# Join stage (attention layer norm, FFN input norm, transposes) merged into the prologue of the second attention's block

A Trainium2 kernel in raw Bass, reviewed for correctness before it was run.

## The reference

~~~python
import numpy as np
import jax
import jax.numpy as jnp
def _softmax(x, axis=-1):
    return jax.nn.softmax(x, axis=axis)
def _gelu(x):
    return jax.nn.gelu(x, approximate=True)
def _silu(x):
    return jax.nn.silu(x)
def _sigmoid(x):
    return jax.nn.sigmoid(x)
def _layernorm(x, axis=-1, eps=1e-05):
    m = jnp.mean(x, axis=axis, keepdims=True)
    v = jnp.var(x, axis=axis, keepdims=True)
    return (x - m) / jnp.sqrt(v + eps)
def _scatter_add(tgt, idx, src, axis=0):
    return tgt.at[idx].add(src)
def _segment_sum(src, seg, n):
    return jax.ops.segment_sum(src, seg, n)
kernel_name = 'mk_sandwich_d1_jaxref_r8_a1e629'
def setup_inputs(seed: int=0):
    np.random.seed(seed)
    _w = jnp.asarray
    def _L0_attn_setup():
        import jax, jax.numpy as jnp
        import numpy as np
        D_MODEL = 256
        N_HEADS = 16
        D_HEAD = D_MODEL // N_HEADS
        key = jax.random.key(seed)
        ks = jax.random.split(key, 5)
        s = 0.02
        return {'x': jax.random.normal(ks[0], (4, 256, D_MODEL), dtype=jnp.float32), 'Wq': jax.random.normal(ks[1], (D_MODEL, D_MODEL), dtype=jnp.float32) * s, 'Wk': jax.random.normal(ks[2], (D_MODEL, D_MODEL), dtype=jnp.float32) * s, 'Wv': jax.random.normal(ks[3], (D_MODEL, D_MODEL), dtype=jnp.float32) * s, 'Wo': jax.random.normal(ks[4], (D_MODEL, D_MODEL), dtype=jnp.float32) * s}
    _L0_attn_in = _L0_attn_setup()
    def _L0_ffn_setup():
        import jax, jax.numpy as jnp
        import numpy as np
        H = 256
        NH = 32
        KVH = 4
        HD = 128
        E = 32
        TOPK = 8
        I = 128
        EPS = 1e-05
        THETA = 10000.0
        def _rmsnorm(x, w, eps=EPS):
            xf = x.astype(jnp.float32)
            var = jnp.mean(xf * xf, axis=-1, keepdims=True)
            return (w * (xf * jax.lax.rsqrt(var + eps))).astype(x.dtype)
        def _rope(x, pos):
            d = x.shape[-1]
            inv_freq = 1.0 / THETA ** (jnp.arange(0, d, 2, dtype=jnp.float32) / d)
            ang = pos.astype(jnp.float32)[:, None] * inv_freq[None, :]
            cos = jnp.cos(ang)[None, :, None, :]
            sin = jnp.sin(ang)[None, :, None, :]
            x1, x2 = jnp.split(x, 2, axis=-1)
            return jnp.concatenate([x1 * cos - x2 * sin, x1 * sin + x2 * cos], axis=-1)
        key = jax.random.key(seed)
        ks = jax.random.split(key, 16)
        s = 0.02
        n = lambda k, shape: jax.random.normal(k, shape, dtype=jnp.float32) * s
        return {'hidden_states': jax.random.normal(ks[0], (1, 64, H), dtype=jnp.float32), 'ln1_w': jnp.ones((H,), jnp.float32), 'ln2_w': jnp.ones((H,), jnp.float32), 'Wq': n(ks[1], (H, NH * HD)), 'Wk': n(ks[2], (H, KVH * HD)), 'Wv': n(ks[3], (H, KVH * HD)), 'Wo': n(ks[4], (NH * HD, H)), 'Wr': n(ks[5], (H, E)), 'expert_bias': jax.random.normal(ks[6], (E,), dtype=jnp.float32) * 0.1, 'Wg': n(ks[7], (E, H, I)), 'Wu': n(ks[8], (E, H, I)), 'Wd': n(ks[9], (E, I, H)), 'Wsg': n(ks[10], (H, I)), 'Wsu': n(ks[11], (H, I)), 'Wsd': n(ks[12], (I, H))}
    _L0_ffn_in = _L0_ffn_setup()
    _d = {'L0_attn_x': _L0_attn_in['x'], 'L0_attn_Wq': _L0_attn_in['Wq'], 'L0_attn_Wk': _L0_attn_in['Wk'], 'L0_attn_Wv': _L0_attn_in['Wv'], 'L0_attn_Wo': _L0_attn_in['Wo'], 'L0_ffn_ln1_w': _L0_ffn_in['ln1_w'], 'L0_ffn_ln2_w': _L0_ffn_in['ln2_w'], 'L0_ffn_Wq': _L0_ffn_in['Wq'], 'L0_ffn_Wk': _L0_ffn_in['Wk'], 'L0_ffn_Wv': _L0_ffn_in['Wv'], 'L0_ffn_Wo': _L0_ffn_in['Wo'], 'L0_ffn_Wr': _L0_ffn_in['Wr'], 'L0_ffn_expert_bias': _L0_ffn_in['expert_bias'], 'L0_ffn_Wg': _L0_ffn_in['Wg'], 'L0_ffn_Wu': _L0_ffn_in['Wu'], 'L0_ffn_Wd': _L0_ffn_in['Wd'], 'L0_ffn_Wsg': _L0_ffn_in['Wsg'], 'L0_ffn_Wsu': _L0_ffn_in['Wsu'], 'L0_ffn_Wsd': _L0_ffn_in['Wsd']}
    _x0 = _d['L0_attn_x']
    _d['L0_attn_x'] = jax.random.normal(jax.random.fold_in(jax.random.key(seed), 1), (4, 256, 256), dtype=_x0.dtype)
    del _x0
    return _d
def reference(L0_attn_x, L0_attn_Wq, L0_attn_Wk, L0_attn_Wv, L0_attn_Wo, L0_ffn_ln1_w, L0_ffn_ln2_w, L0_ffn_Wq, L0_ffn_Wk, L0_ffn_Wv, L0_ffn_Wo, L0_ffn_Wr, L0_ffn_expert_bias, L0_ffn_Wg, L0_ffn_Wu, L0_ffn_Wd, L0_ffn_Wsg, L0_ffn_Wsu, L0_ffn_Wsd):
    def _L0_attn_ref(x, Wq, Wk, Wv, Wo):
        import jax, jax.numpy as jnp
        import numpy as np
        D_MODEL = 256
        N_HEADS = 16
        D_HEAD = D_MODEL // N_HEADS
        B, T, D = x.shape
        H, Dh = (N_HEADS, D_HEAD)
        q = (x @ Wq.T).reshape(B, T, H, Dh).transpose(0, 2, 1, 3)
        k = (x @ Wk.T).reshape(B, T, H, Dh).transpose(0, 2, 1, 3)
        v = (x @ Wv.T).reshape(B, T, H, Dh).transpose(0, 2, 1, 3)
        scale = Dh ** (-0.5)
        scores = jnp.einsum('bhqd,bhkd->bhqk', q, k) * scale
        causal = jnp.tril(jnp.ones((T, T), dtype=bool))
        scores = jnp.where(causal, scores, -jnp.inf)
        attn = jax.nn.softmax(scores, axis=-1)
        out = jnp.einsum('bhqk,bhkd->bhqd', attn, v)
        out = out.transpose(0, 2, 1, 3).reshape(B, T, D)
        return out @ Wo.T
    def _L0_ffn_ref(hidden_states, ln1_w, ln2_w, Wq, Wk, Wv, Wo, Wr, expert_bias, Wg, Wu, Wd, Wsg, Wsu, Wsd):
        import jax, jax.numpy as jnp
        import numpy as np
        H = 256
        NH = 32
        KVH = 4
        HD = 128
        E = 32
        TOPK = 8
        I = 128
        EPS = 1e-05
        THETA = 10000.0
        def _rmsnorm(x, w, eps=EPS):
            xf = x.astype(jnp.float32)
            var = jnp.mean(xf * xf, axis=-1, keepdims=True)
            return (w * (xf * jax.lax.rsqrt(var + eps))).astype(x.dtype)
        def _rope(x, pos):
            d = x.shape[-1]
            inv_freq = 1.0 / THETA ** (jnp.arange(0, d, 2, dtype=jnp.float32) / d)
            ang = pos.astype(jnp.float32)[:, None] * inv_freq[None, :]
            cos = jnp.cos(ang)[None, :, None, :]
            sin = jnp.sin(ang)[None, :, None, :]
            x1, x2 = jnp.split(x, 2, axis=-1)
            return jnp.concatenate([x1 * cos - x2 * sin, x1 * sin + x2 * cos], axis=-1)
        B, S, _ = hidden_states.shape
        resid = hidden_states
        h = _rmsnorm(hidden_states, ln1_w)
        pos = jnp.arange(S)
        q = (h @ Wq).reshape(B, S, NH, HD)
        k = (h @ Wk).reshape(B, S, KVH, HD)
        v = (h @ Wv).reshape(B, S, KVH, HD)
        q = _rope(q, pos)
        k = _rope(k, pos)
        rep = NH // KVH
        k = jnp.repeat(k, rep, axis=2)
        v = jnp.repeat(v, rep, axis=2)
        scores = jnp.einsum('bqhd,bkhd->bhqk', q, k) / jnp.sqrt(jnp.float32(HD))
        causal = jnp.tril(jnp.ones((S, S), dtype=bool))
        scores = jnp.where(causal[None, None], scores, jnp.float32(-1000000000.0))
        attn = jax.nn.softmax(scores, axis=-1)
        o = jnp.einsum('bhqk,bkhd->bqhd', attn, v).reshape(B, S, NH * HD) @ Wo
        x = resid + o
        resid = x
        h = _rmsnorm(x, ln2_w)
        t = h.reshape(-1, H)
        T = t.shape[0]
        router_scores = jax.nn.sigmoid(t @ Wr)
        _, idx = jax.lax.top_k(router_scores + expert_bias[None, :], TOPK)
        w = jnp.take_along_axis(router_scores, idx, axis=1)
        w = w / jnp.sum(w, axis=-1, keepdims=True)
        wfull = jnp.zeros((T, E), jnp.float32).at[jnp.arange(T)[:, None], idx].set(w)
        g = jnp.einsum('th,ehi->tei', t, Wg)
        u = jnp.einsum('th,ehi->tei', t, Wu)
        act = jax.nn.silu(g) * u
        moe = jnp.einsum('tei,te,eih->th', act, wfull, Wd)
        shared = jax.nn.silu(t @ Wsg) * (t @ Wsu) @ Wsd
        return resid + (moe + shared).reshape(B, S, H)
    x = L0_attn_x
    x = x + _layernorm(_L0_attn_ref(_layernorm(x, axis=-1), L0_attn_Wq, L0_attn_Wk, L0_attn_Wv, L0_attn_Wo), axis=-1)
    x = x + _layernorm(_L0_ffn_ref(_layernorm(x, axis=-1), L0_ffn_ln1_w, L0_ffn_ln2_w, L0_ffn_Wq, L0_ffn_Wk, L0_ffn_Wv, L0_ffn_Wo, L0_ffn_Wr, L0_ffn_expert_bias, L0_ffn_Wg, L0_ffn_Wu, L0_ffn_Wd, L0_ffn_Wsg, L0_ffn_Wsu, L0_ffn_Wsd), axis=-1)
    return x
_drawn_inputs = setup_inputs
def setup_inputs(seed=0):
    import zlib
    import numpy as np
    out = dict(_drawn_inputs(seed))
    spreads = {'L0_ffn_ln1_w': (1.0, 0.6), 'L0_ffn_ln2_w': (1.0, 0.6)}
    factors = {'L0_ffn_Wq': 8.0,
     'L0_ffn_Wk': 8.0,
     'L0_ffn_Wr': 8.0,
     'L0_ffn_expert_bias': 8.0,
     'L0_ffn_Wg': 8.0,
     'L0_ffn_Wu': 8.0,
     'L0_ffn_Wd': 8.0,
     'L0_ffn_Wsg': 8.0,
     'L0_ffn_Wsu': 8.0,
     'L0_ffn_Wsd': 8.0}
    for name, (base, spread) in spreads.items():
        noise = np.random.default_rng([zlib.crc32(name.encode()), seed]).standard_normal(out[name].shape)
        drawn = base * np.exp(spread * noise) if base else spread * noise
        out[name] = jnp.asarray(drawn.astype(out[name].dtype))
    for name, factor in factors.items():
        out[name] = (out[name] * factor).astype(out[name].dtype)
    return out
~~~

## The kernel before

This version passed the check below.

Parts that the change does not touch are left out, as marked.

~~~python
from contextlib import ExitStack
import numpy as np
import concourse.bass as bass
from concourse import mybir
F32 = mybir.dt.float32
F32R = mybir.dt.float32r
BF16 = mybir.dt.bfloat16
ALU = mybir.AluOpType
ACT = mybir.ActivationFunctionType
AX = mybir.AxisListType.X
PART = 128
NB, SEQ, D = 4, 256, 256
NC = D // PART
NTT = SEQ // PART
NT = NB * NTT
SLOT = 2 * NC * SEQ
EPS = 1e-5
NEG = -1e30
HPI, PAIRS = 8, 4
PCOLS = PART + SEQ
A_HEADS, A_DH = 16, 16
A_ITS = NB * A_HEADS // HPI
A_QKV = 3 * HPI * A_DH
STACK = 64
KV, DH = 4, 128
B_ITS = NB * KV
B_QKV = HPI * DH + 2 * DH
B_WQ = NC * B_QKV
B_WO = HPI * D
B_W = B_WQ + B_WO
WQUART = B_W // 4
NE, TOPK, FF = 32, 8, 128
EW = 2 * NC * FF + D
def wait(eng, sem, value):
    if isinstance(value, int) and value <= 0:
        return
    eng.wait_ge(sem, value)
def three(nc, out, w_hi, w_lo, m_hi, m_lo, start, stop, skip=False):
    nc.tensor.matmul(out, w_lo, m_hi, start=start, stop=False, skip_group_check=skip)
    nc.tensor.matmul(out, w_hi, m_lo, start=False, stop=False, skip_group_check=skip)
    return nc.tensor.matmul(out, w_hi, m_hi, start=False, stop=stop, skip_group_check=skip)
class Machine:
    def __init__(self, nc, ctx):
        self.nc = nc
        self.ctx = ctx
        self.tag = ""
    def sb(self, name, shape, dt=F32, ctx=None):
        return (ctx or self.ctx).enter_context(self.nc.sbuf_tensor(self.tag + name, shape, dt))
    def sem(self, name, ctx=None):
        return (ctx or self.ctx).enter_context(self.nc.semaphore(self.tag + name))
class Norm:
    LN = (0,)
    RMS = (2,)
    LN_AND_RMS = (0, 1)
    def __init__(self, m, ctx, name, kinds=LN):
        self.m, self.kinds = m, kinds
        K = len(kinds)
# ... lines 58 to 67 left out
    def link(self, instruction):
        self.steps += 1
        instruction.then_inc(self.step, 1)
        return self.steps
    def moments(self, dve, b, tile, arrived=None):
        nc = self.m.nc
        lo, hi = NTT * b, NTT * (b + 1)
# ... lines 75 to 94 left out
        last.then_inc(self.var_ready, 1)
    def roots(self, act, b):
        den = self.den[:, :, NTT * b:NTT * (b + 1)]
        act.wait_ge(self.var_ready, b + 1)
        self.m.nc.scalar.activation(den, den, ACT.Sqrt).then_inc(self.root_ready, 1)
    def factors(self, dve, b):
        nc = self.m.nc
        lo, hi = NTT * b, NTT * (b + 1)
        dve.wait_ge(self.root_ready, b + 1)
        at = self.link(nc.vector.reciprocal(self.factor[:, :, lo:hi], self.den[:, :, lo:hi]))
        dve.wait_ge(self.step, at)
        for i in range(len(self.kinds)):
            last = nc.vector.scalar_tensor_tensor(
                out=self.shift[:, i, lo:hi], in0=self.mv[:, lo:hi, 0], scalar=-1.0,
                in1=self.factor[:, i, lo:hi], op0=ALU.mult, op1=ALU.mult)
        last.then_inc(self.ready, 1)
    def apply(self, act, out, src, t, i=0):
        factor = self.factor[:, i, t:t + 1]
        if t % NTT == 0:
            act.wait_ge(self.ready, t // NTT + 1)
        if self.kinds[i] == 2:
            return self.m.nc.scalar.activation(out, src, ACT.Copy, scale=factor)
        return self.m.nc.scalar.activation(out, src, ACT.Identity, scale=factor,
                                           bias=self.shift[:, i, t:t + 1])
class Turn:
    def __init__(self, m, ctx, name, src, dst, first_bank=0, weight=None):
        self.m, self.src, self.dst, self.weight, self.first_bank = m, src, dst, weight, first_bank
        self.rows_ready = m.sem(name + "_rows_ready", ctx=ctx)
        self.turned = m.sem(name + "_turned", ctx=ctx)
        self.hi_done = m.sem(name + "_hi_done", ctx=ctx)
        self.lo_done = m.sem(name + "_lo_done", ctx=ctx)
    def bank(self, b):
        return self.m.banks[:, self.first_bank + b, :].rearrange("p (c t) -> p c t", c=NC)
    def slot(self, b, part, c):
        at = b * SLOT + part * NC * SEQ + c * SEQ
        return self.dst[:, at:at + SEQ]
    def tensor(self, pe, b):
        nc = self.m.nc
        pe.wait_ge(self.rows_ready, b + 1)
        for t in range(NTT):
            for c in range(NC):
                last = nc.tensor.transpose(self.bank(b)[:, c, t * PART:(t + 1) * PART],
                                           self.src[:, NTT * b + t, c * PART:(c + 1) * PART],
                                           self.m.ident[:])
        last.then_inc(self.turned, 1)
    def scalar(self, act, b):
        nc = self.m.nc
        act.wait_ge(self.turned, b + 1)
        for c in range(NC):
            scale = 1.0 if self.weight is None else self.weight[:, c:c + 1]
            last = nc.scalar.activation(self.slot(b, 0, c), self.bank(b)[:, c, :], ACT.Copy,
                                        scale=scale)
        last.then_inc(self.hi_done, 1)
    def vector(self, dve, b):
        nc = self.m.nc
        dve.wait_ge(self.hi_done, b + 1)
        for c in range(NC):
            scale = 1.0 if self.weight is None else self.weight[:, c:c + 1]
            last = nc.vector.scalar_tensor_tensor(
                out=self.slot(b, 1, c), in0=self.bank(b)[:, c, :], scalar=scale,
                in1=self.slot(b, 0, c).bitcast(F32), op0=ALU.mult, op1=ALU.subtract)
        last.then_inc(self.lo_done, 1)
def pipeline(stages):
    for s in range(NB + max(lag for lag, _ in stages)):
        for lag, stage in stages:
            if 0 <= s - lag < NB:
                stage(s - lag)
def prepare(m, dram):
    nc = m.nc
    m.tag = "pre_"
    with ExitStack() as ctx:
        w_nat = m.sb("w_nat", [PART, 4, NC, D], ctx=ctx)
        norm = Norm(m, ctx, "ln_x")
        turn = Turn(m, ctx, "x", m.rows, m.act_t)
        sem = lambda name: m.sem(name, ctx=ctx)
        x_loaded = [sem(f"x_loaded{t}") for t in range(NT)]
        w_loaded = [sem(f"w_loaded{i}") for i in range(4)]
        tables_loaded = sem("tables_loaded")
        zeroed, const_ready = sem("zeroed"), sem("const_ready")
        w_turned, w_hi, w_lo = sem("w_turned"), sem("w_hi"), sem("w_lo")
        block = ctx.enter_context(nc.Block())
        def w_bank(i):
            return (m.qt_ps, m.pj_ps)[i % 2][:].rearrange("p (c n) -> p c n", c=NC)
        def w_slot(i, part):
            if i == 3:
                at = part * NC * D
                return m.a_wo[:, at:at + NC * D].rearrange("p (c n) -> p c n", c=NC)
            at = part * 2 * NC * A_QKV
            half = m.a_wqkv[:, at:at + 2 * NC * A_QKV]
            return half.rearrange("p (g c n) -> p c g n", g=2, c=NC)[:, :, :, i * PART:(i + 1) * PART]
        @block.sync
        def _(sp):
            x = dram["x"].rearrange("b (t p) d -> p (b t) d", p=PART)
            for t in range(NT):
                sp.dma_start(m.x[:, t, :], x[:, t, :]).then_inc(x_loaded[t], 16)
            sp.dma_start(m.rope[:], dram["rope"]).then_inc(tables_loaded, 16)
            for i, name in enumerate(("ln1_w", "ln2_w")):
                sp.dma_start(m.lnw[:, i, :], dram[name].rearrange("(c p) -> p c", p=PART),
                             allow_slow_non_contiguous=True).then_inc(tables_loaded, 16)
            for dst, src in group_weights(m, dram, 0):
                sp.dma_start(dst, src).then_inc(tables_loaded, 16)
            sp.wait_ge(tables_loaded, 16 * (3 + W_DMAS))
        @block.gpsimd
        def _(pool):
            for buf in (m.ident, m.ident16, m.mask):
                nc.gpsimd.memset(buf[:], 0.0).then_inc(zeroed, 1)
            pool.wait_ge(zeroed, 3)
            for buf in (m.ident, m.ident16):
                nc.gpsimd.affine_select(out=buf[:], in_=buf[:], compare_op=ALU.not_equal, fill=1.0,
                                        base=0, pattern=[[-1, PART]],
                                        channel_multiplier=1).then_inc(const_ready, 1)
            nc.gpsimd.affine_select(out=m.mask[:], in_=m.mask[:], compare_op=ALU.is_ge, fill=NEG,
                                    base=0, pattern=[[-1, PART]],
                                    channel_multiplier=1).then_inc(const_ready, 1)
            nc.gpsimd.memset(m.b_w[:, 2 * B_W:4 * B_W].bitcast(F32), 0.0)
            nc.gpsimd.memset(m.q_stack[:].bitcast(F32), 0.0)
            nc.gpsimd.memset(m.acc[:], 0.0)
        def pe_weights(pe, i):
            if i == 0:
# ... lines 214 to 234 left out
        def act_rows(act, b):
            for t in range(NTT * b, NTT * (b + 1)):
                last = norm.apply(act, m.rows[:, t, :], m.x[:, t, :], t)
            last.then_inc(turn.rows_ready, 1)
        @block.scalar
        def _(act):
# ... lines 241 to 255 left out
        def _(dve):
            arrived = lambda t: dve.wait_ge(x_loaded[t], 16)
            pipeline(((0, lambda b: norm.moments(dve, b, lambda t: m.x[:, t, :], arrived)),
                      (1, lambda b: turn.vector(dve, b)), (0, lambda b: norm.factors(dve, b)),
                      (0, lambda i: dve_weights(dve, i))))
class Attention:
    DRAIN = 5
    ITS = UNITS = 0
    UNROLL = 1
    LATE_NEXT = False
    QUERIES_LATE = None
    POOL_NORMALISES = False
    def __init__(self, m, ctx, tag):
        self.m, self.ctx = m, ctx
        m.tag = tag
# ... lines 271 to 305 left out
    COPIED = 3
# ... lines 307 to 337 left out
    def stage(self, it, p, lag):
        P = PAIRS * it + p - lag
# ... lines 340 to 449 left out
    def dve_add(self, dve, it):
        into = self.m.acc[:, bass.ds(self.batch(it) * (NTT * D), NTT * D)]
        wait(dve, self.w_done, self.projected(it))
        wait(dve, self.y_added, it)
        self.m.nc.vector.tensor_tensor(into, self.m.y_ps[:], into, ALU.add).then_inc(self.y_added, 1)
    def slot_dve(self, dve, it, p, units=True):
        if now := self.stage(it, p, 0):
# ... lines 457 to 475 left out
        if p == 0 and not (isinstance(it, int) and it < 2):
            self.dve_add(dve, it - 2)
    def run(self, eng, slot, middles):
        for it in range(2):
            for p in range(PAIRS):
# ... lines 481 to 493 left out
class AttentionA(Attention):
    ITS, UNITS = A_ITS, 4
    LATE_NEXT = True
    UNROLL = 2
    POOL_NORMALISES = True
    schedule = ((), (0,), (1,), (2, 3))
    def __init__(self, m, ctx):
        super().__init__(m, ctx, "a_")
        sb, sem = self.sb, self.sem
# ... lines 503 to 527 left out
    def weights(self, part, c, group):
        at = part * 2 * NC * A_QKV + c * A_QKV
        return self.m.a_wqkv[:, bass.ds(group * (NC * A_QKV) + at, A_QKV)]
    def pe_unit(self, pe, it, u):
        nc, m = self.m.nc, self.m
        n = self.UNITS * it + u
# ... lines 534 to 646 left out
    def stack_views(self, it, u):
# ... lines 648 to 652 left out
        return heads(q, HPI), heads(k, HPI), v, qs, ks
    def act_unit(self, act, it, u):
        nc, m = self.m.nc, self.m
        n = self.UNITS * it + u
        wait(act, self.unit_full, n + 1)
        if u < NTT:
            wait(act, self.qt_full, PAIRS * (it - 1))
            wait(act, self.unit_free, self.UNITS * it)
            q, k, _, qs, ks = self.stack_views(it, u)
            for src, dst in ((q, qs[:, :, 0:2, :]), (k, ks[:, :, 0:3:2, :])):
# ... lines 663 to 665 left out
        else:
# ... lines 667 to 670 left out
            act.sem_inc(self.unit_free, 1)
    def dve_unit(self, dve, it, u):
        if u >= NTT:
            return
# ... lines 675 to 684 left out
    def build(self, dram):
# ... lines 686 to 689 left out
        def _(sp):
            def load(it, b):
                if not isinstance(it, int):
                    sp.wait_ge(self.unit_full, self.UNITS * (it - 1) + NTT)
                sp.dma_start(self.src_t[:].bitcast(F32), self.m.act_t[:, bass.ds(b * SLOT, SLOT)].bitcast(F32),
                             ).then_inc(self.src_loaded, 16)
# ... lines 696 to 717 left out
        def _(act):
# ... lines 719 to 721 left out
            for u in range(NTT):
                split_weights(u)
                self.act_unit(act, 0, u)
            self.act_queries(act, 0, 0, 0)
            for u in range(NTT, self.UNITS):
                split_weights(u)
                self.act_unit(act, 0, u)
            self.run(act, self.slot_act, middles)
        @block.vector
        def _(dve):
            for u in range(self.UNITS):
                self.dve_unit(dve, 0, u)
            self.run(dve, self.slot_dve, middles)
W_DMAS = 4
# ... lines 736 to 745 left out
class AttentionB(Attention):
    ITS, UNITS = B_ITS, 7
    KV0, KV1, Q00, Q01, KT, Q10, Q11 = range(7)
    schedule = ((KV0, KV1), (Q00, Q01), (KT,), (Q10, Q11))
    Q_OF = {Q00: (0, 0), Q01: (0, 1), Q10: (1, 0), Q11: (1, 1)}
    KV_OF = {KV0: 0, KV1: 1}
    ROT = {KV0: 0, KV1: 1, Q00: 2, Q01: 3, Q10: 4, Q11: 5}
    NROT = len(ROT)
    def __init__(self, m, ctx):
        super().__init__(m, ctx, "b_")
        sb, sem = self.sb, self.sem
        self.w, self.w_raw = m.b_w, m.b_w_raw
        self.raw = sb("raw", [PART, 2, 4 * DH])
        self.cos_part = sb("cos_part", [PART, 2, 4 * DH])
        self.sin_part = sb("sin_part", [PART, 2, 4 * DH])
        self.q_row = sb("q_row", [PART, 2, NTT, 4 * DH])
        self.k_row = sb("k_row", [PART, NTT, DH])
        self.v_row = sb("v_row", [PART, 2 * NTT * DH])
        self.kt = sb("kt", [PART, 2 * 2 * SEQ], F32R)
        self.v = sb("v", [PART, 2, NTT, DH], F32R)
        self.ot = sb("ot", [PART, 2, 2, 2 * SEQ], F32R)
        self.w_loaded = sem("w_loaded")
        self.w_hi = sem("w_hi")
        self.w_ready = sem("w_ready")
        self.raw_ready = sem("raw_ready")
        self.cos_ready = sem("cos_ready")
        self.sin_ready = sem("sin_ready")
        self.rotated = sem("rotated")
        self.kt_hi = sem("kt_hi")
    @staticmethod
    def batch(it):
        return it % NB
    @staticmethod
    def projected(it):
        return PAIRS * (it + 1)
    def w_at(self, it, part, offset, n):
        group = it // NB
        return self.w[:, bass.ds((group % 2) * (2 * B_W) + (part * B_W + offset), n)]
    def pe_unit(self, pe, it, u):
        nc, m = self.m.nc, self.m
        n = self.UNITS * it + u
        if u == self.KT:
            wait(pe, self.rotated, self.NROT * it + self.ROT[self.KV1] + 1)
            wait(pe, self.unit_free, n)
            for t in range(NTT):
                last = nc.tensor.transpose(m.pj_ps[:, t * PART:(t + 1) * PART], self.k_row[:, t, :],
                                           m.ident[:])
            last.then_inc(self.unit_full, 1)
            return
        self.wait_src(pe, it)
        wait(pe, self.w_ready, 4 * (it // NB) + 3)
        wait(pe, self.unit_free, n)
        if u in self.Q_OF:
            half, t = self.Q_OF[u]
            col, width = half * 4 * DH, 4 * DH
        else:
            t = self.KV_OF[u]
# ... lines 803 to 808 left out
    def pe_queries_t(self, pe, it, p, P):
        nc, m = self.m.nc, self.m
        half = p // 2
        unit = self.Q01 if half == 0 else self.Q11
        wait(pe, self.rotated, self.NROT * it + self.ROT[unit] + 1)
        wait(pe, self.qt_ready, P)
        for h in range(2):
            head = 2 * (p % 2) + h
            for t in range(NTT):
                at = h * SEQ + t * PART
                last = nc.tensor.transpose(m.qt_ps[:, at:at + PART],
                                           self.q_row[:, half, t, head * DH:(head + 1) * DH], m.ident[:])
        last.then_inc(self.qt_full, 1)
# ... lines 822 to 886 left out
    def dve_queries(self, dve, it, p, P):
        wait(dve, self.qt_hi, P + 1)
        self.m.nc.vector.tensor_tensor(self.qt[:, p % 2, 1, :], self.m.qt_ps[:],
                                       self.qt[:, p % 2, 0, :].bitcast(F32),
                                       ALU.subtract).then_inc(self.qt_ready, 1)
    def act_unit(self, act, it, u):
        nc, m = self.m.nc, self.m
        wait(act, self.unit_full, self.UNITS * it + u + 1)
        if u == self.KT:
            wait(act, self.s_full, 2 * PAIRS * (it - 1))
# ... lines 897 to 909 left out
        act.sem_inc(self.unit_free, 1)
    def dve_unit(self, dve, it, u):
        nc, m = self.m.nc, self.m
        if u == self.KT:
# ... lines 914 to 923 left out
        out, x, factor = self.rotation(u, self.cos_part, 0)
        nc.vector.tensor_tensor(out, x, factor, ALU.mult).then_inc(self.cos_ready, 1)
    def rotation(self, u, product, kind):
        par = self.ROT[u] % 2
# ... lines 928 to 936 left out
    def pool_unit(self, pool, it, u):
# ... lines 938 to 944 left out
        out, x, factor = self.rotation(u, self.sin_part, 1)
        nc.gpsimd.tensor_tensor(out, x, factor, ALU.mult).then_inc(self.sin_ready, 1)
        wait(pool, self.cos_ready, r + 1)
        wait(pool, self.sin_ready, r + 1)
# ... lines 949 to 952 left out
        else:
            t = self.KV_OF[u]
            wait(pool, self.unit_full, self.UNITS * (it - 1) + self.KT + 1)
            out, n = self.k_row[:, t, :], DH
        nc.gpsimd.tensor_tensor(out, self.cos_part[:, par, 0:n], self.sin_part[:, par, 0:n],
                                ALU.add).then_inc(self.rotated, 1)
    def quarter(self, it, part=None):
        q = (it % NB) * WQUART
        if part is None:
            return self.w_raw[:, bass.ds(q, WQUART)]
        group = it // NB + 1
# ... lines 964 to 970 left out
    def slot_pool(self, pool, it, p, units=True):
        if not self.stage(it, p, 0):
            return
        if units:
            for u in self.schedule[p]:
                self.pool_unit(pool, it + 1, u)
        if p == PAIRS - 2 and self.more_weights(it):
            wait(pool, self.w_hi, it + 1)
            self.m.nc.gpsimd.tensor_tensor(self.quarter(it, 1), self.quarter(it),
                                           self.quarter(it, 0).bitcast(F32),
                                           ALU.subtract).then_inc(self.w_ready, 1)
    def more_weights(self, it):
        return it < B_ITS - NB if isinstance(it, int) else self.splitting
    def build(self, dram):
        nc, m = self.m.nc, self.m
        middles = ((2, self.ITS - NB), (self.ITS - NB, self.ITS - 1))
        block = self.ctx.enter_context(nc.Block())
        @block.sync
        def _(sp):
            def load_weights(g):
                wait(sp, self.w_ready, 4 * g)
                for dst, src in group_weights(m, dram, g):
                    sp.dma_start(dst, src).then_inc(self.w_loaded, 16)
            def load_batch(it, b):
                if not (isinstance(it, int) and it == self.COPIED):
                    sp.wait_ge(self.unit_full, self.UNITS * it)
                sp.dma_start(self.src_t[:].bitcast(F32), m.act_t[:, b * SLOT:(b + 1) * SLOT].bitcast(F32),
                             ).then_inc(self.src_loaded, 16)
            load_weights(1)
            load_batch(3, 3)
            with sp.Fori(1, KV - 1) as g:
                load_batch(NB * g, 0)
                load_batch(NB * g + 1, 1)
                load_weights(g + 1)
                load_batch(NB * g + 2, 2)
                load_batch(NB * g + 3, 3)
            for b in range(NB):
                load_batch(NB * (KV - 1) + b, b)
            sp.wait_ge(self.src_loaded, 16 * (self.ITS - self.COPIED))
        @block.gpsimd
        def _(pool):
            pool.sem_inc(self.w_ready, 4)
            for u in range(self.UNITS):
                self.pool_unit(pool, 0, u)
            self.run(pool, self.slot_pool, middles)
        @block.tensor
        def _(pe):
            for u in range(self.UNITS):
                self.pe_unit(pe, 0, u)
            self.pe_queries_t(pe, 0, 0, 0)
            self.run(pe, self.slot_pe, middles)
        @block.scalar
        def _(act):
            for u in range(self.UNITS):
                self.act_unit(act, 0, u)
            self.act_queries(act, 0, 0, 0)
            self.run(act, self.slot_act, middles)
        @block.vector
        def _(dve):
            for u in range(self.UNITS):
                self.dve_unit(dve, 0, u)
            self.dve_queries(dve, 0, 0, 0)
            self.run(dve, self.slot_dve, middles)
def join(m):
    nc = m.nc
    m.tag = "join_"
    with ExitStack() as ctx:
        norm_a = Norm(m, ctx, "ln_a")
        norm_f = Norm(m, ctx, "ln_f", Norm.LN_AND_RMS)
        turn = Turn(m, ctx, "h", m.rows, m.act_t, weight=m.lnw[:, 0, :])
        acc = m.acc[:].rearrange("p (t d) -> p t d", t=NT)
        attn_ready = m.sem("attn_ready", ctx=ctx)
        x1_ready = m.sem("x1_ready", ctx=ctx)
        block = ctx.enter_context(nc.Block())
        @block.vector
        def _(dve):
            def arrived(t):
                dve.wait_ge(x1_ready, t // NTT + 1)
            pipeline(((0, lambda b: norm_a.moments(dve, b, lambda t: acc[:, t, :])),
                      (1, lambda b: norm_f.moments(dve, b, lambda t: m.x[:, t, :], arrived)),
                      (0, lambda b: norm_a.factors(dve, b)),
                      (2, lambda b: turn.vector(dve, b)),
                      (1, lambda b: norm_f.factors(dve, b))))
        @block.scalar
        def _(act):
            def attention(b):
                for t in range(NTT * b, NTT * (b + 1)):
                    last = norm_a.apply(act, m.rows[:, t, :], acc[:, t, :], t)
                last.then_inc(attn_ready, 1)
            def ffn_input(b):
                for i, out in ((1, m.rows), (0, acc)):
                    for t in range(NTT * b, NTT * (b + 1)):
                        last = norm_f.apply(act, out[:, t, :], m.x[:, t, :], t, i)
                    if i == 1:
                        last.then_inc(turn.rows_ready, 1)
            pipeline(((0, lambda b: norm_a.roots(act, b)), (1, lambda b: norm_f.roots(act, b)),
                      (0, attention), (2, lambda b: turn.scalar(act, b)), (1, ffn_input)))
        @block.gpsimd
        def _(pool):
            for b in range(NB):
                pool.wait_ge(attn_ready, b + 1)
                rows = slice(NTT * b, NTT * (b + 1))
                nc.gpsimd.tensor_tensor(m.x[:, rows, :], m.x[:, rows, :], m.rows[:, rows, :],
                                        ALU.add).then_inc(x1_ready, 1)
        @block.tensor
        def _(pe):
            for b in range(NB):
                turn.tensor(pe, b)
def experts(m, dram):
    nc = m.nc
    m.tag = "moe_"
    half = NT * PART // 2
    steps = 2 * (NE + 1)
    with ExitStack() as ctx:
        sb = lambda name, shape, dt=F32: m.sb(name, shape, dt, ctx=ctx)
        sem = lambda name: m.sem(name, ctx=ctx)
        wr_raw = sb("wr_raw", [PART, NC, NE])
        wr = sb("wr", [PART, 2, NC, NE], F32R)
        bias = sb("bias", [PART, NE])
        score = sb("score", [PART, NT, NE])
        biased = sb("biased", [PART, NT, NE])
        best = sb("best", [PART, NT, TOPK])
        struck = sb("struck", [PART, NT, NE])
        gate = sb("gate", [PART, NT, NE])
        gsum = sb("gsum", [PART, NT])
        gate_t = sb("gate_t", [NE, NT * PART])
        w_raw = [sb(f"w_raw{i}", [PART, EW]) for i in range(2)]
        w = [sb(f"w{i}", [PART, 2, EW], F32R) for i in range(2)]
        share = [sb(f"share{i}", [PART, NT * PART]) for i in range(2)]
        silu = [sb(f"silu{i}", [PART, half]) for i in range(2)]
        scaled = [sb(f"scaled{i}", [PART, half]) for i in range(2)]
        hidden = [sb(f"hidden{i}", [PART, half]) for i in range(2)]
        hid = [sb(f"hid{i}", [PART, 2, half], F32R) for i in range(2)]
        norm = Norm(m, ctx, "rms", Norm.RMS)
        turn = Turn(m, ctx, "h", m.rows, m.act_t, first_bank=4, weight=m.lnw[:, 1, :])
        final = Norm(m, ctx, "ln_o")
        wr_loaded, wr_hi, wr_ready = sem("wr_loaded"), sem("wr_hi"), sem("wr_ready")
        routed, sigmoid_done, route = sem("routed"), sem("sigmoid_done"), sem("route")
# ... lines 1109 to 1125 left out
        out_done = sem("out_done")
        acc = m.acc[:].rearrange("p (t d) -> p t d", t=NT)
        gu = [[m.banks[:, 2 * i + j, :] for j in range(2)] for i in range(2)]
        sums = m.banks[:, 4:8, :].rearrange("p k (a d) -> p (k a) d", a=2)
        act_b = m.act_t[:].rearrange("p (b n) -> p b n", b=NB)
        UP = 2 * NC * FF
        def tokens(part, c, t):
# ... lines 1133 to 1150 left out
        def _(sp):
# ... lines 1152 to 1172 left out
            for b in range(NB):
# ... lines 1174 to 1177 left out
                sp.dma_start(dram["out"].rearrange("b (t p) d -> b p t d", p=PART)[b],
                             m.rows[:, NTT * b:NTT * (b + 1), :]).then_inc(out_done, 16)
            sp.wait_ge(out_done, 16 * NB)
        def pe_up(pe, e, n, par):
            H = 2 * e + n
# ... lines 1183 to 1191 left out
        def pe_down(pe, e, n, par, first=False, end=False):
            H = 2 * e + n
# ... lines 1194 to 1202 left out
        def _(pe):
            def router(b):
                if b == 0:
                    pe.wait_ge(wr_ready, 1)
                pe.wait_ge(turn.lo_done, b + 1)
                for t in range(NTT * b, NTT * (b + 1)):
                    for c in range(NC):
# ... lines 1210 to 1243 left out
        def act_silu(act, e, n):
            H = 2 * e + n
# ... lines 1246 to 1248 left out
        def act_hidden(act, e, n):
            H = 2 * e + n
# ... lines 1251 to 1262 left out
        def _(act):
# ... lines 1264 to 1268 left out
            nc.scalar.activation(wr[:, 0, :, :], wr_raw[:], ACT.Copy).then_inc(wr_hi, 1)
            def rows(b):
                for t in range(NTT * b, NTT * (b + 1)):
                    last = norm.apply(act, m.rows[:, t, :], acc[:, t, :], t)
                last.then_inc(turn.rows_ready, 1)
            pipeline(((0, lambda b: b and norm.roots(act, b)), (1, lambda b: turn.scalar(act, b)),
                      (0, rows)))
# ... lines 1276 to 1308 left out
        def pool_scale(pool, e, n, par):
            H = 2 * e + n
            wait(pool, silu_done, H + 1)
            wait(pool, hidden_done, H - 1)
            nc.gpsimd.tensor_tensor(scaled[n][:], silu[n][:], share[par][:, n * half:(n + 1) * half],
                                    ALU.mult).then_inc(scaled_done, 1)
        def pool_expert(pool, e, par, k, more=True):
            wait(pool, share_loaded[par], 16 * k)
# ... lines 1317 to 1322 left out
        def _(pool):
            nc.gpsimd.memset(share[0][:], 1.0).then_inc(ones_ready, 1)
            pool_split_up(pool, 0, 0)
            pool_split_down(pool, 0, 0)
# ... lines 1327 to 1335 left out
            for b in range(NB - 1):
                pool.wait_ge(ln_done, b + 1)
                rows = slice(NTT * b, NTT * (b + 1))
                nc.gpsimd.tensor_tensor(m.rows[:, rows, :], m.rows[:, rows, :], m.x[:, rows, :],
                                        ALU.add).then_inc(added, 1)
        def dve_hidden(dve, e, n):
            H = 2 * e + n
            wait(dve, scaled_done, H + 1)
            wait(dve, hid_ready, H - 1)
            nc.vector.tensor_tensor(hidden[n][:], gu[n][1], scaled[n][:], ALU.mult).then_inc(hidden_done, 1)
        def dve_split(dve, e, n):
            H = 2 * e + n
# ... lines 1348 to 1355 left out
        def dve_route(dve):
# ... lines 1357 to 1379 left out
            nc.vector.tensor_tensor(gate[:], gate[:], gsum[:].unsqueeze(2).to_broadcast([PART, NT, NE]),
                                    ALU.mult).then_inc(gates_ready, 1)
        @block.vector
        def _(dve):
            norm.moments(dve, 0, lambda t: acc[:, t, :])
            dve.wait_ge(wr_hi, 1)
            nc.vector.tensor_tensor(wr[:, 1, :, :], wr_raw[:], wr[:, 0, :, :].bitcast(F32),
                                    ALU.subtract).then_inc(wr_ready, 1)
            pipeline(((0, lambda b: b and norm.moments(dve, b, lambda t: acc[:, t, :])),
                      (1, lambda b: turn.vector(dve, b)), (0, lambda b: norm.factors(dve, b))))
            dve_route(dve)
            dve_hidden(dve, 0, 0)
            dve_hidden(dve, 0, 1)
            dve_split(dve, 0, 0)
            with dve.Fori(1, NE + 1) as e:
                dve_expert(dve, e)
            dve_split(dve, NE, 1)
            def total(b):
                dve.wait_ge(down_done, steps - 1 if b < NB // 2 else steps)
                rows = slice(NTT * b, NTT * (b + 1))
                nc.vector.tensor_tensor(acc[:, rows, :], sums[:, rows, :], acc[:, rows, :],
                                        ALU.add).then_inc(ended, 1)
            def arrived(t):
                dve.wait_ge(ended, t // NTT + 1)
            pipeline(((0, total), (1, lambda b: final.factors(dve, b)),
                      (0, lambda b: final.moments(dve, b, lambda t: acc[:, t, :], arrived))))
            dve.wait_ge(ln_done, NB)
            rows = slice(NTT * (NB - 1), NT)
            nc.vector.tensor_tensor(m.rows[:, rows, :], m.rows[:, rows, :], m.x[:, rows, :],
                                    ALU.add).then_inc(last_added, 1)
def program(nc, dram):
    with ExitStack() as ctx:
        m = Machine(nc, ctx)
        m.banks = ctx.enter_context(nc.psum_tensor("banks", [PART, 8, 512], F32))
        m.s_ps = m.banks[:, 0:2, :]
        m.pt_ps = m.banks[:, 2:4, :].rearrange("p k n -> p (k n)")
        m.qt_ps, m.pj_ps, m.o_ps, m.y_ps = (m.banks[:, 4 + i, :] for i in range(4))
        m.ident = m.sb("ident", [PART, PART])
        m.ident16 = m.sb("ident16", [PART, PART], BF16)
        m.mask = m.sb("mask", [PART, PART], BF16)
        m.rope = m.sb("rope_sb", [PART, 4, NTT, DH])
        m.lnw = m.sb("lnw", [PART, 2, NC])
        m.x = m.sb("x", [PART, NT, D])
        m.acc = m.sb("acc", [PART, NT * D])
        m.act_t = m.sb("act_t", [PART, NB * SLOT], F32R)
        weights = ctx.enter_context(ExitStack())
        m.b_w = m.sb("b_w", [PART, 2 * 2 * B_W], F32R, ctx=weights)
        m.b_w_raw = m.sb("b_w_raw", [PART, B_W], ctx=weights)
        with ExitStack() as early:
            m.rows = m.sb("rows1", [PART, NT, D], ctx=early)
            m.a_wqkv = m.sb("a_wqkv", [PART, 2 * 2 * NC * A_QKV], F32R, ctx=early)
            m.a_wo = m.sb("a_wo", [PART, 2 * NC * D], F32R, ctx=early)
            m.q_stack = m.sb("a_q_stack", [PART, 2 * NTT * HPI * PART], F32R, ctx=early)
            prepare(m, dram)
            with ExitStack() as stage:
                AttentionA(m, stage).build(dram)
            join(m)
        with ExitStack() as stage:
            AttentionB(m, stage).build(dram)
        weights.close()
        with ExitStack() as late:
            m.tag = ""
            m.rows = m.sb("rows2", [PART, NT, D], ctx=late)
            experts(m, dram)
_NAMES = {
    "x": "L0_attn_x", "a_wq": "L0_attn_Wq", "a_wk": "L0_attn_Wk", "a_wv": "L0_attn_Wv",
    "a_wo": "L0_attn_Wo", "ln1_w": "L0_ffn_ln1_w", "ln2_w": "L0_ffn_ln2_w", "b_wq": "L0_ffn_Wq",
    "b_wk": "L0_ffn_Wk", "b_wv": "L0_ffn_Wv", "b_wo": "L0_ffn_Wo", "wr": "L0_ffn_Wr",
    "expert_bias": "L0_ffn_expert_bias", "wg": "L0_ffn_Wg", "wu": "L0_ffn_Wu", "wd": "L0_ffn_Wd",
    "wsg": "L0_ffn_Wsg", "wsu": "L0_ffn_Wsu", "wsd": "L0_ffn_Wsd",
}
def rope_tables():
    freq = (np.float32(1.0) / np.float32(10000.0) ** (np.arange(0, DH, 2, dtype=np.float32) / np.float32(DH)))
    angle = (np.arange(SEQ, dtype=np.float32)[:, None] * freq[None, :]).astype(np.float64)
    cos, sin = np.cos(angle), np.sin(angle)
    tables = np.stack([np.concatenate([cos, cos], 1), np.concatenate([-sin, sin], 1)])
    both = np.concatenate([tables / np.sqrt(float(DH)), tables]).astype(np.float32)
    return np.ascontiguousarray(both.reshape(4, NTT, PART, DH).transpose(2, 0, 1, 3))
def kernel(**inputs):
    import concourse.bacc as bacc
    from concourse.bass_utils import run_bass_kernel_spmd
    nc = bacc.Bacc("TRN2", target_bir_lowering=False, num_devices=1)
    arrays, dram = {}, {}
    for name, source in _NAMES.items():
        a = np.ascontiguousarray(inputs[source])
        arrays["in_" + name] = a
        dram[name] = nc.dram_tensor("in_" + name, a.shape, F32, kind="ExternalInput").ap()
    arrays["rope"] = rope_tables()
    dram["rope"] = nc.dram_tensor("rope", arrays["rope"].shape, F32, kind="ExternalInput").ap()
    dram["gates"] = nc.dram_tensor("gates", (NE, NT * PART), F32, kind="Internal").ap()
    dram["out"] = nc.dram_tensor("out", (NB, SEQ, D), F32, kind="ExternalOutput").ap()
# ... lines 1471 to 1474 left out
~~~

## The change

The separate `join(m)` block between the two attention layers is removed, and its work runs at the head of `AttentionB`'s block, so that the first projection units overlap the later batches' norms and transposes. A `Join` class hands VectorE, ScalarE and GpSimd their lists of pipeline stages, and `pipeline` gains a `between` hook that runs iteration 0's units at steps 3, 4 and 5 on ScalarE and VectorE. The normalised rows live in the still unused `prob` buffer. The residual copy of the normalised input moves from ScalarE to GpSimd, and ScalarE now produces a batch's rows before it evacuates the transposes of the batch before it.

~~~diff
--- before.py
+++ after.py
@@ -153,13 +153,15 @@
             last = nc.vector.scalar_tensor_tensor(
                 out=self.slot(b, 1, c), in0=self.bank(b)[:, c, :], scalar=scale,
                 in1=self.slot(b, 0, c).bitcast(F32), op0=ALU.mult, op1=ALU.subtract)
         last.then_inc(self.lo_done, 1)
-def pipeline(stages):
+def pipeline(stages, between=None):
     for s in range(NB + max(lag for lag, _ in stages)):
         for lag, stage in stages:
             if 0 <= s - lag < NB:
                 stage(s - lag)
+        if between:
+            between(s)
 def prepare(m, dram):
     nc = m.nc
     m.tag = "pre_"
     with ExitStack() as ctx:
@@ -771,8 +773,11 @@
         self.cos_ready = sem("cos_ready")
         self.sin_ready = sem("sin_ready")
         self.rotated = sem("rotated")
         self.kt_hi = sem("kt_hi")
+        rows = self.prob[:].rearrange("p a h n -> p (a h n)")[:, 0:NT * D]
+        self.join = Join(m, ctx, rows.rearrange("p (t d) -> p t d", t=NT))
+    BEHIND_STEP = {3: (KV0, KV1), 4: (Q00, Q01), 5: (KT, Q10, Q11)}
     @staticmethod
     def batch(it):
         return it % NB
     @staticmethod
@@ -996,8 +1001,9 @@
                     sp.wait_ge(self.unit_full, self.UNITS * it)
                 sp.dma_start(self.src_t[:].bitcast(F32), m.act_t[:, b * SLOT:(b + 1) * SLOT].bitcast(F32),
                              ).then_inc(self.src_loaded, 16)
             load_weights(1)
+            sp.wait_ge(self.join.turn.lo_done, NB)
             load_batch(3, 3)
             with sp.Fori(1, KV - 1) as g:
                 load_batch(NB * g, 0)
                 load_batch(NB * g + 1, 1)
@@ -1009,74 +1015,87 @@
             sp.wait_ge(self.src_loaded, 16 * (self.ITS - self.COPIED))
         @block.gpsimd
         def _(pool):
             pool.sem_inc(self.w_ready, 4)
+            pipeline(self.join.gpsimd(pool))
             for u in range(self.UNITS):
                 self.pool_unit(pool, 0, u)
             self.run(pool, self.slot_pool, middles)
+        def behind(eng, unit):
+            def work(s):
+                for u in self.BEHIND_STEP.get(s, ()):
+                    unit(eng, 0, u)
+            return work
         @block.tensor
         def _(pe):
-            for u in range(self.UNITS):
-                self.pe_unit(pe, 0, u)
+            turn = self.join.turn
+            turn.tensor(pe, 0)
+            turn.tensor(pe, 1)
+            pe.wait_ge(turn.lo_done, 1)
+            for s in (3, 4, 5):
+                for u in self.BEHIND_STEP[s]:
+                    self.pe_unit(pe, 0, u)
+                if s < 5:
+                    turn.tensor(pe, s - 1)
             self.pe_queries_t(pe, 0, 0, 0)
+            pe.wait_ge(turn.lo_done, NB)
             self.run(pe, self.slot_pe, middles)
         @block.scalar
         def _(act):
-            for u in range(self.UNITS):
-                self.act_unit(act, 0, u)
+            pipeline(self.join.scalar(act), behind(act, self.act_unit))
             self.act_queries(act, 0, 0, 0)
             self.run(act, self.slot_act, middles)
         @block.vector
         def _(dve):
-            for u in range(self.UNITS):
-                self.dve_unit(dve, 0, u)
+            pipeline(self.join.vector(dve), behind(dve, self.dve_unit))
             self.dve_queries(dve, 0, 0, 0)
+            dve.wait_ge(self.join.f_ready, NB)
             self.run(dve, self.slot_dve, middles)
-def join(m):
-    nc = m.nc
-    m.tag = "join_"
-    with ExitStack() as ctx:
-        norm_a = Norm(m, ctx, "ln_a")
-        norm_f = Norm(m, ctx, "ln_f", Norm.LN_AND_RMS)
-        turn = Turn(m, ctx, "h", m.rows, m.act_t, weight=m.lnw[:, 0, :])
-        acc = m.acc[:].rearrange("p (t d) -> p t d", t=NT)
-        attn_ready = m.sem("attn_ready", ctx=ctx)
-        x1_ready = m.sem("x1_ready", ctx=ctx)
-        block = ctx.enter_context(nc.Block())
-        @block.vector
-        def _(dve):
-            def arrived(t):
-                dve.wait_ge(x1_ready, t // NTT + 1)
-            pipeline(((0, lambda b: norm_a.moments(dve, b, lambda t: acc[:, t, :])),
-                      (1, lambda b: norm_f.moments(dve, b, lambda t: m.x[:, t, :], arrived)),
-                      (0, lambda b: norm_a.factors(dve, b)),
-                      (2, lambda b: turn.vector(dve, b)),
-                      (1, lambda b: norm_f.factors(dve, b))))
-        @block.scalar
-        def _(act):
-            def attention(b):
-                for t in range(NTT * b, NTT * (b + 1)):
-                    last = norm_a.apply(act, m.rows[:, t, :], acc[:, t, :], t)
-                last.then_inc(attn_ready, 1)
-            def ffn_input(b):
-                for i, out in ((1, m.rows), (0, acc)):
-                    for t in range(NTT * b, NTT * (b + 1)):
-                        last = norm_f.apply(act, out[:, t, :], m.x[:, t, :], t, i)
-                    if i == 1:
-                        last.then_inc(turn.rows_ready, 1)
-            pipeline(((0, lambda b: norm_a.roots(act, b)), (1, lambda b: norm_f.roots(act, b)),
-                      (0, attention), (2, lambda b: turn.scalar(act, b)), (1, ffn_input)))
-        @block.gpsimd
-        def _(pool):
-            for b in range(NB):
-                pool.wait_ge(attn_ready, b + 1)
-                rows = slice(NTT * b, NTT * (b + 1))
-                nc.gpsimd.tensor_tensor(m.x[:, rows, :], m.x[:, rows, :], m.rows[:, rows, :],
-                                        ALU.add).then_inc(x1_ready, 1)
-        @block.tensor
-        def _(pe):
-            for b in range(NB):
-                turn.tensor(pe, b)
+class Join:
+    def __init__(self, m, ctx, rows):
+        self.m, self.rows = m, rows
+        self.norm_a = Norm(m, ctx, "ln_a")
+        self.norm_f = Norm(m, ctx, "ln_f", Norm.LN_AND_RMS)
+        self.turn = Turn(m, ctx, "h", rows, m.act_t, weight=m.lnw[:, 0, :])
+        self.acc = m.acc[:].rearrange("p (t d) -> p t d", t=NT)
+        self.attn_ready = m.sem("attn_ready", ctx=ctx)
+        self.x1_ready = m.sem("x1_ready", ctx=ctx)
+        self.f_ready = m.sem("f_ready", ctx=ctx)
+    def vector(self, dve):
+        x, acc, norm_a, norm_f = self.m.x, self.acc, self.norm_a, self.norm_f
+        def arrived(t):
+            dve.wait_ge(self.x1_ready, t // NTT + 1)
+        return ((0, lambda b: norm_a.moments(dve, b, lambda t: acc[:, t, :])),
+                (1, lambda b: norm_f.moments(dve, b, lambda t: x[:, t, :], arrived)),
+                (0, lambda b: norm_a.factors(dve, b)),
+                (2, lambda b: self.turn.vector(dve, b)),
+                (1, lambda b: norm_f.factors(dve, b)))
+    def scalar(self, act):
+        def attention(b):
+            for t in range(NTT * b, NTT * (b + 1)):
+                last = self.norm_a.apply(act, self.rows[:, t, :], self.acc[:, t, :], t)
+            last.then_inc(self.attn_ready, 1)
+        def ffn_input(b):
+            for t in range(NTT * b, NTT * (b + 1)):
+                last = self.norm_f.apply(act, self.rows[:, t, :], self.m.x[:, t, :], t, 1)
+            last.then_inc(self.turn.rows_ready, 1)
+        return ((0, lambda b: self.norm_a.roots(act, b)), (1, lambda b: self.norm_f.roots(act, b)),
+                (0, attention), (1, ffn_input), (2, lambda b: self.turn.scalar(act, b)))
+    def gpsimd(self, pool):
+        m, nc, norm = self.m, self.m.nc, self.norm_f
+        def add(b):
+            pool.wait_ge(self.attn_ready, b + 1)
+            rows = slice(NTT * b, NTT * (b + 1))
+            nc.gpsimd.tensor_tensor(m.x[:, rows, :], m.x[:, rows, :], self.rows[:, rows, :],
+                                    ALU.add).then_inc(self.x1_ready, 1)
+        def residual(b):
+            pool.wait_ge(norm.ready, b + 1)
+            for t in range(NTT * b, NTT * (b + 1)):
+                last = nc.gpsimd.tensor_scalar(self.acc[:, t, :], m.x[:, t, :],
+                                               norm.factor[:, 0, t:t + 1], norm.shift[:, 0, t:t + 1],
+                                               ALU.mult, ALU.add)
+            last.then_inc(self.f_ready, 1)
+        return ((0, add), (1, residual))
 def experts(m, dram):
     nc = m.nc
     m.tag = "moe_"
     half = NT * PART // 2
@@ -1432,9 +1451,8 @@
             m.q_stack = m.sb("a_q_stack", [PART, 2 * NTT * HPI * PART], F32R, ctx=early)
             prepare(m, dram)
             with ExitStack() as stage:
                 AttentionA(m, stage).build(dram)
-            join(m)
         with ExitStack() as stage:
             AttentionB(m, stage).build(dram)
         weights.close()
         with ExitStack() as late:
~~~

## The check

The check is the build for the chip, then a run in the instruction-level simulator with its race detector on. The run must end, and the outputs must be finite and agree with the reference within bounds. The ways it can end:

A. it passes
B. a data race: two accesses to the same memory (SBUF, PSUM or DRAM) that nothing orders, a PSUM bank conflict among them
C. a semaphore race: a wait that different increments can meet, or an increment or clear that is not ordered with a wait and can change what the wait sees
D. deadlock or hang: instructions wait on each other for ever, whether the build finds the cycle, the simulator stops, or the run times out
E. NaN or inf turns up in an output or on the way
F. wrong values: finite, but they differ from the reference by more than the check allows
G. a read of memory that was never written or still holds another tile's data, or an access out of bounds
H. the build refuses the kernel: no space, an operand or instruction that the hardware rules do not allow, or a check of the builder such as low-precision accumulation
I. the chip stops the program with an error

## The review, before the run

**Cross-engine order in the new pipeline (least trusted).** Every engine runs its list in order and blocks at its waits, so the lists of ScalarE and VectorE must agree at each step `s`.

VectorE's list is `norm_a.moments` (lag 0), `norm_f.moments` (1), `norm_a.factors` (0), `turn.vector` (2), `norm_f.factors` (1). This is the old order.

ScalarE's old list ended `(0, attention), (2, turn.scalar), (1, ffn_input)`. The new one ends `(0, attention), (1, ffn_input), (2, turn.scalar)`, so the last two are swapped.

- s=0: `roots_a(0)`, `factors_a(0)`, `attention(0)` and Pool `add(0)` all complete.
- s=1: VectorE runs `moments_a(1)`, `moments_f(0)`, `factors_a(1)` and `factors_f(0)`, and `norm_f.ready` becomes 1. ScalarE runs `roots_a(1)`, `roots_f(0)` and `attention(1)`. Then `ffn_input(0)` needs `ready` ≥ 1 and passes. No lag-2 stage runs yet. PE runs `turn.tensor(0)`, and `turned` becomes 1.
- s=2, VectorE: `moments_a(2)`, `moments_f(1)` and `factors_a(2)` pass. `turn.vector(0)` then stops at `dve.wait_ge(self.hi_done, b + 1)`, which needs 1. `norm_f.factors(1)` stands behind it.
- s=2, ScalarE: `roots_a(2)`, `roots_f(1)` and `attention(2)` pass. `ffn_input(1)` then starts at t=2. `if t % NTT == 0: act.wait_ge(self.ready, t // NTT + 1)` asks for `norm_f.ready` ≥ 2. `turn.scalar(0)` stands behind it.

In the code shown, `hi_done` is raised only by `turn.scalar`, and a Norm's `ready` only by `factors`, once per batch. VectorE therefore waits for ScalarE's `turn.scalar(0)`, while ScalarE waits for VectorE's `norm_f.factors(1)`. Each increment lies behind the other engine's wait. The values stay at `hi_done` = 0 and `norm_f.ready` = 1 for ever.

The other engines cannot break the cycle. PE stops in `turn.tensor(1)` on `rows_ready` ≥ 2. Pool stops first in `residual(1)` on `ready` ≥ 2. SP stops on `lo_done` ≥ 4. The old order escaped because `turn.scalar(0)` came first and released VectorE.

**Work that runs before the stop.**
- `rows` (in `prob`): `attention(b)` writes and Pool `add(b)` reads. `ffn_input(b)` overwrites only after `x1_ready`, `norm_f.moments` and `norm_f.ready`. Ordered.
- `m.x`: Pool adds after `attn_ready`. VectorE reads after `x1_ready`, and ScalarE after `ready`. Ordered.
- `m.acc`: Pool's `residual(b)` overwrites after `norm_f.ready`, which follows both readers of that batch. Ordered.

**Later parts, if the cycle were removed.**
- PSUM: the turns use banks 0 to 3, the prologue's projections and query transposes use banks 5 and 4, and `pe.wait_ge(turn.lo_done, NB)` guards the first scores in banks 0 and 1. Safe.
- `act_t`: PE waits `lo_done` ≥ 1 before iteration 0. SP waits `lo_done` ≥ `NB` before `load_batch(3, 3)`. Safe.
- `prob`: PE's `lo_done` wait precedes the first scores, so the probabilities cannot overwrite rows still to be transposed. Safe.
- `acc`: VectorE waits `f_ready` ≥ `NB` before `run`, and that semaphore has four increments. Safe.
- Units at steps 3, 4 and 5: PE issues KV0 and KV1 before `turn.tensor(2)`, and ScalarE reaches them at s=3 before it needs `turned` ≥ 3. Consistent.
- Pool reaches its units after `residual(3)`, which needs `norm_f.ready` = 4. VectorE produces that at s=4, before its Q units wait on `rotated`. Consistent.

**Build.** `Join` is resolved at call time, and the `b_` tag keeps its names distinct. The declarations of `prob` and of Norm's tensors are hidden. The rows need 2048 fp32 elements per partition. Pool's `tensor_scalar` touches SBUF only. Numerics are unchanged apart from the engine that forms the residual.

Chances: A 2%, B 2%, C 1%, D 91%, E 0.5%, F 1%, G 0.5%, H 1.5%, I 0.5%.

Forecast: D.

## The result

The version deadlocked.

~~~text
DeadlockException: Deadlock detected!
simulate(): machine quiescent with 45 timeline(s) still parked — deadlock:
  core 0 I-2838: parked on SemWait { wait: SyncWait { sync_type: semaphore, id: 194, ant_name: Some("b_h_lo_done"), wait_mode: sem_ge_imm, wait_value: Some(4), wait_reg: None }, receive_overhead_ns: 0 }
  core 0 I-2915: parked on SemWait { wait: SyncWait { sync_type: semaphore, id: 190, ant_name: Some("b_ln_f_ready"), wait_mode: sem_ge_imm, wait_value: Some(2), wait_reg: None }, receive_overhead_ns: 35 }
  core 0 I-2916: parked on DeviceAcquire { device: Engine { engine: Pool, component: WAIT_STAGE }, role: OTHER, parts: DeviceParts { mask: 65535, mode: 0 } }
  core 0 I-2918: parked on DeviceAcquire { device: Engine { engine: Pool, component: WAIT_STAGE }, role: OTHER, parts: DeviceParts { mask: 65535, mode: 0 } }
  core 0 I-2920: parked on DeviceAcquire { device: Engine { engine: Pool, component: WAIT_STAGE }, role: OTHER, parts: DeviceParts { mask: 65535, mode: 0 } }
  core 0 I-2921: parked on DeviceAcquire { device: Engine { engine: Pool, component: WAIT_STAGE }, role: OTHER, parts: DeviceParts { mask: 65535, mode: 0 } }
  core 0 I-2923: parked on DeviceAcquire { device: Engine { engine: Pool, component: WAIT_STAGE }, role: OTHER, parts: DeviceParts { mask: 65535, mode: 0 } }
  core 0 I-2924: parked on DeviceAcquire { device: Engine { engine: Pool, component: WAIT_STAGE }, role: OTHER, parts: DeviceParts { mask: 65535, mode: 0 } }
  core 0 I-2926: parked on DeviceAcquire { device: Engine { engine: Pool, component: WAIT_STAGE }, role: OTHER, parts: DeviceParts { mask: 65535, mode: 0 } }
  core 0 I-2928: parked on DeviceAcquire { device: Engine { engine: Pool, component: WAIT_STAGE }, role: OTHER, parts: DeviceParts { mask: 65535, mode: 0 } }
  core 0 I-3239: parked on DeviceAcquire { device: Engine { engine: PE, component: WAIT_STAGE }, role: OTHER, parts: DeviceParts { mask: 65535, mode: 0 } }
  core 0 I-3239: parked on SemWait { wait: SyncWait { sync_type: semaphore, id: 191, ant_name: Some("b_h_rows_ready"), wait_mode: sem_ge_imm, wait_value: Some(2), wait_reg: None }, receive_overhead_ns: 29 }
  core 0 I-3240: parked on DeviceAcquire { device: Engine { engine: PE, component: WAIT_STAGE }, role: OTHER, parts: DeviceParts { mask: 65535, mode: 0 } }
  core 0 I-3241: parked on DeviceAcquire { device: Engine { engine: PE, component: WAIT_STAGE }, role: OTHER, parts: DeviceParts { mask: 65535, mode: 0 } }
  core 0 I-3242: parked on DeviceAcquire { device: Engine { engine: PE, component: WAIT_STAGE }, role: OTHER, parts: DeviceParts { mask: 65535, mode: 0 } }
[cut]
~~~

## The repair

A later version passed the same check. Against the failing version:

~~~diff
--- before.py
+++ after.py
@@ -1061,20 +1061,20 @@
         self.x1_ready = m.sem("x1_ready", ctx=ctx)
         self.f_ready = m.sem("f_ready", ctx=ctx)
     def vector(self, dve):
         x, acc, norm_a, norm_f = self.m.x, self.acc, self.norm_a, self.norm_f
         def arrived(t):
             dve.wait_ge(self.x1_ready, t // NTT + 1)
         return ((0, lambda b: norm_a.moments(dve, b, lambda t: acc[:, t, :])),
                 (1, lambda b: norm_f.moments(dve, b, lambda t: x[:, t, :], arrived)),
                 (0, lambda b: norm_a.factors(dve, b)),
-                (2, lambda b: self.turn.vector(dve, b)),
-                (1, lambda b: norm_f.factors(dve, b)))
+                (1, lambda b: norm_f.factors(dve, b)),
+                (2, lambda b: self.turn.vector(dve, b)))
     def scalar(self, act):
         def attention(b):
             for t in range(NTT * b, NTT * (b + 1)):
                 last = self.norm_a.apply(act, self.rows[:, t, :], self.acc[:, t, :], t)
             last.then_inc(self.attn_ready, 1)
         def ffn_input(b):
             for t in range(NTT * b, NTT * (b + 1)):
                 last = self.norm_f.apply(act, self.rows[:, t, :], self.m.x[:, t, :], t, 1)
             last.then_inc(self.turn.rows_ready, 1)
~~~

## Why

The fault is a disagreement between the stage orders of ScalarE and VectorE in the `Join` class. Each engine runs its own list in order and stops at the first wait that is not met.

**The two orders.** ScalarE's list ends `(0, attention), (1, ffn_input), (2, lambda b: self.turn.scalar(act, b))`. VectorE's list ends with `self.turn.vector(dve, b)` at lag 2 and then `norm_f.factors(dve, b)` at lag 1. The old ScalarE list had `turn.scalar` before `ffn_input`; the change swapped these two and left VectorE's order alone.

**Up to s=1.** No lag-2 stage runs yet. VectorE runs `norm_f.factors(0)`, so `norm_f.ready` is 1. `ffn_input(0)` asks for 1 and passes.

**At s=2, code order on each engine.**
- ScalarE: `ffn_input(1)` stands before `turn.scalar(0)`. Its first tile is t=2, so `act.wait_ge(self.ready, t // NTT + 1)` asks for 2.
- VectorE: `turn.vector(0)` stands before `norm_f.factors(1)`. It opens with `dve.wait_ge(self.hi_done, b + 1)`, which asks for 1.

ScalarE's waiter needs `norm_f.factors(1)`, which stands behind VectorE's waiter. VectorE's waiter needs `turn.scalar(0)`, which stands behind ScalarE's waiter. Neither increment can be reached.

**The tool's message.** The lines printed before the cut show bystanders:
- `b_ln_f_ready` at 2 is Pool in `residual(1)`.
- `b_h_rows_ready` at 2 is PE in `turn.tensor(1)`.
- `b_h_lo_done` at 4 is SP's wait before `load_batch(3, 3)`.

The lines that would name ScalarE and VectorE are not among those printed, but the bystanders place both engines. In Pool's list `add(2)` precedes `residual(1)`, so `attn_ready` had reached 3 and ScalarE had finished `attention(2)`. `rows_ready` below 2 means that `ffn_input(1)` had not finished, and the only wait in that stretch is on `norm_f.ready` at 2.

`attention(2)` needs `norm_a.ready` at 3, so VectorE was past `norm_a.factors(2)`. It had not finished `norm_f.factors(1)`. Its only unmet wait in between is `hi_done` at 1: `roots_f(1)` precedes `attention(2)` on ScalarE, so the root count was already there.

**The repair.** It makes one swap, in `Join.vector`: `norm_f.factors` now stands before `turn.vector`. At s=2 VectorE raises `ready` to 2 before it waits on `hi_done`. `ffn_input(1)` then runs, `turn.scalar(0)` raises `hi_done`, and `turn.vector(0)` follows. The same order serves every later step.

This removes the cycle itself and does not merely quiet the check. Nothing else differs, so the rest of the failing version passes as written. Putting `turn.scalar` back before `ffn_input` on ScalarE would also break this cycle (not run).

**Not settled.** The parked lines of ScalarE and VectorE are not printed, so their exact waits rest on the deduction above.

## On a chip

Yes, it would hang on a chip as well: the cycle lies in each engine's program order and its semaphore waits, and does not depend on timing. In the Trainium skill, the page "Debugging Trainium Hangs" lists an unsatisfiable set of semaphore waits among the causes of a kernel hang. No chip run is shown.

## The review in hindsight

The review was right in both cause and letter. The deciding step was to notice that ScalarE's last two stages had been swapped while VectorE's list was "the old order", and then to trace s=2 with numbers: `ffn_input(1)` asks for `norm_f.ready` ≥ 2, and `turn.vector(0)` asks for `hi_done` of 1.

It went on to ask whether any other engine could break the cycle, and named where each one stops: PE on `rows_ready` ≥ 2, Pool in `residual(1)` on `ready` ≥ 2, SP on `lo_done` ≥ 4. All three appear in the tool's message with those values. Its later checks of banks, `act_t`, `prob` and `acc` agree with the repaired version passing with those parts unchanged. It has no real flaw to name.

## What to carry to other kernels

When stages are reordered on one engine of a software pipeline, write the lists of all engines side by side and walk the first step at which every lag is active; here steps 0 and 1 passed and only s=2 closed the cycle. For each wait, find the increment that satisfies it and check that it does not stand behind a wait that needs one of the waiter's own later stages. In a deadlock report, the engines named may be bystanders: use the last wait each has passed to locate the engines that hold the cycle.
